# A change to a kernel

A Trainium2 kernel in raw Bass. Each change is traced through the code before it is run; then its result is given, and at the end why.

## The inputs

From the reference program:

~~~python
kernel_name = 'mk_macaron_d2_jaxref_r8_595ff7'
~~~

The reference program's inputs, by name, type and shape:

~~~text
L0_attn_x: float32 [4, 1024, 128]
L0_attn_Wq: float32 [128, 128]
L0_attn_Wk: float32 [128, 128]
L0_attn_Wv: float32 [128, 128]
L0_attn_Wo: float32 [128, 128]
L0_attn_norm_w: float32 [128]
L0_ffn_Wg: float32 [128, 8]
L0_ffn_W1: float32 [8, 128, 256]
L0_ffn_W2: float32 [8, 256, 128]
L1_attn_key_in: float32 [256, 4, 128]
L1_attn_value_in: float32 [256, 4, 128]
L1_attn_ln_g: float32 [128]
L1_attn_ln_b: float32 [128]
L1_attn_Wu: float32 [256, 128]
L1_attn_bu: float32 [256]
L1_attn_Wv: float32 [256, 128]
L1_attn_bv: float32 [256]
L1_attn_Wb: float32 [128, 128]
L1_attn_bb: float32 [128]
L1_attn_qqw: float32 [128]
L1_attn_qqb: float32 [128]
L1_attn_qkw: float32 [128]
L1_attn_qkb: float32 [128]
L1_attn_lqw: float32 [128]
L1_attn_lqb: float32 [128]
L1_attn_lkw: float32 [128]
L1_attn_lkb: float32 [128]
L1_attn_Wo: float32 [128, 256]
L1_attn_bo: float32 [128]
L1_attn_w_rel: float32 [127]
L1_ffn_Wr: float32 [8, 128]
L1_ffn_W1: float32 [8, 128, 512]
L1_ffn_b1: float32 [8, 512]
L1_ffn_W2: float32 [8, 512, 128]
L1_ffn_b2: float32 [8, 128]
~~~

## The kernel

This version passes the check below. Parts that the changes do not touch are left out, as marked.

~~~python
from contextlib import ExitStack
import concourse.bass as bass
from concourse import mybir
F32 = mybir.dt.float32
BF16 = mybir.dt.bfloat16
I32 = mybir.dt.int32
ALU = mybir.AluOpType
ACT = mybir.ActivationFunctionType
AX = mybir.AxisListType.X
ds = bass.ds
P = 128
E = 8
NMAX = 512
C_IDENT = 0
C_NEGMASK = 128
C_STRICT = 256
C_SAMEEXP = 384
C_RANK = 512
C_RESET = 520
C_END = 520 + 256
def program(nc, d, out):
    B, L, D = d["x"].shape
    T = B * L
    NT = T // P
    NS = T // NMAX
    TPS = NMAX // P
# ... lines 27 to 29 left out
    CAP = T // E
    EH = d["wuT"].shape[1]
    assert D == P and NT * E == 256 and EH == 2 * P and B == 4
    ctx = ExitStack()
    with ctx:
        def sb(name, shape, dt=F32):
            return ctx.enter_context(nc.sbuf_tensor(name, shape, dt))
        def sem(name):
            return ctx.enter_context(nc.semaphore(name))
        def sems(stage, *names):
            return {n: sem(f"{stage}_{n}") for n in names}
        class Signals(dict):
            def at(self, name, count):
                return self[name], self.base[name] + count
        kinds = {}
        def layer_sems(kind, totals):
            have = kinds.setdefault(kind, {})
            s = Signals()
            s.base = {}
            for n, total in totals.items():
                if n not in have:
                    have[n] = [sem(f"{kind}_{n}"), 0]
                s[n], s.base[n] = have[n]
                have[n][1] += total
            return s
        bank = [ctx.enter_context(nc.psum_tensor(f"bank{i}", [P, NMAX], F32)) for i in range(8)]
        x = sb("x", [P, NT, P])
        RW = P + 2
        rows = sb("rows", [P, NT, RW])
# ... lines 59 to 71 left out
        ones_bf = sb("ones_bf", [P, P], BF16)
        ones_f = sb("ones_f", [P, P])
# ... lines 74 to 82 left out
        BR = 96
        BW = P + F1 + 2 * EH
# ... lines 85 to 88 left out
        wqT, wkT, wvT, woT = (sb(n, [P, P]) for n in ("wqT_s", "wkT_s", "wvT_s", "woT_s"))
        wvh, wvl = sb("wvh", [P, P], BF16), sb("wvl", [P, P], BF16)
        normw = sb("normw", [P, 1])
        woTn = sb("woTn", [P, P])
        wuv = sb("wuv", [P, 2 * EH])
        wuvh, wuvl = sb("wuvh", [P, 2 * EH], BF16), sb("wuvl", [P, 2 * EH], BF16)
        wbT = sb("wbT_s", [P, P])
        wo1 = sb("wo1", [P, EH // P, P])
        cols = sb("cols", [P, 8])
        rot = sb("rot", [P, B, P])
        rotqk = sb("rotqk", [P, B, 2 * P])
        wrel = sb("wrel", [P, 4])
        bias10 = sb("bias10", [P, 10])
        bo_b = sb("bo_b", [P, P])
        stats = sb("stats", [P, NT, 6])
        mean = sb("mean", [P, NT])
        nwt = sb("nwt", [P, 8, NT])
        rt = sb("rt", [P, 12, NT * E])
        rotb = rt[0:1, 0:B, :]
        small = sb("small", [P, 6, NT])
        pT = rt[:, 10, :]
        pjunk = rt[:, 11, :]
        srch = sb("srch", [P, 24])
        thr_in = sb("thr_in", [E, 2, P])
        thr = sb("thr", [P, 2 * E])
        eqb = sb("eqb", [P, NT * E], BF16)
        W = 2 * P
        PAIRS = {1: T // W + E, 2: 2 * T // W + E}
        SLOT_TILES = {k: 2 * n for k, n in PAIRS.items()}
        CHUNK = 8
        CP = CHUNK // 2
        BODY = 2 * CP
        dest = sb("dest", [P, 2, NT], I32)
        slot_i = sb("slot_i", [P, 2, NT], I32)
        per_e = sb("per_e", [P, 6, E])
        per_ei = sb("per_ei", [P, 2, E], I32)
        starts = sb("starts", [1, 2, PAIRS[2]])
# ... lines 126 to 132 left out
        pr = sems("prep", "pool", "w0h", "w0l", "w1h", "w1l", "gla", "gau", "gau_mm", "rows")
# ... lines 134 to 139 left out
        def load_sync(sp):
# ... lines 141 to 154 left out
            for t, n in ((wuv[:, 0:EH], "wvT1"), (wuv[:, EH:2 * EH], "wuT"), (wbT[:], "wbT"), (cols[:, 0:7], "cols"),
                         (rot[:], "rot"), (wo1[:], "wo1")):
                sp.dma_start(t, d[n]).then_inc(ld["gau"], 16)
            sp.dma_start(wrel[:], d["wrel"].partition_broadcast(P)).then_inc(ld["gau"], 16)
            sp.dma_start(bo_b[:], d["bo"].partition_broadcast(P)).then_inc(ld["gau"], 16)
            sp.wait_ge(pr["w1l"], 1)
            for e in range(E):
                sp.dma_start(st_w2_1[:, e], d["w2_1"][e].rearrange("(c p) n -> p c n", p=P)).then_inc(ld["w1b"], 16)
        def load_pads(sp):
            for name, n in (("moe2", "pad1"), ("moe3", "pad2"), ("moe6", "pad2")):
                sp.dma_start(slots[name], d[n]).then_inc(ld["pad"], 16)
        def rows_pool(pool):
# ... lines 167 to 169 left out
            n = 0
            def done(ins):
                nonlocal n
                n += 1
                ins.then_inc(pr["rows"], 1)
                pool.wait_ge(pr["rows"], n)
            done(nc.gpsimd.memset(brows[:], 0.0))
            done(nc.gpsimd.memset(f, 0.0))
            for q in (0, 32, 64):
                pool.dma_start(f[q:q + E], d["brows"]).then_inc(ld["rows"], 16)
            pool.wait_ge(ld["rows"], 16 * 3)
            done(nc.gpsimd.tensor_copy(a, f))
            done(nc.gpsimd.tensor_tensor(f, f, a, ALU.subtract))
# ... lines 183 to 186 left out
        ROWS_DONE = 2 + 4 + 3
        LD_W0 = 16
        LD_W1 = 16 * 2
        LD_GAU = 16 * 8
        LD_GLA = 16 * 5
        def layernorm(src, dst, source_ready, gb=None, halves=True, turn=True):
            s = layer_sems("ln", dict(stat=NT, aggr=6, rsqrt=1 + RSQRT_STEPS, norm=NT, turned=NS * turn,
                                      copied=NS * turn * (1 + halves), low=NS * halves))
            s.update(begun=False, src=src, dst=dst, ready=source_ready, gb=gb, halves=halves, copies=2 if halves else 1)
            return s
        def inverse_sqrt(dve, chain, n0, value, res):
            t, y, a, b = (nwt[:, i, :] for i in range(1, 5))
            n = n0
            def done(ins):
                nonlocal n
                n += 1
                ins.then_inc(chain, 1)
                dve.wait_ge(chain, n)
            done(nc.vector.tensor_scalar(t.bitcast(I32), value.bitcast(I32), 1, None, ALU.logical_shift_right))
# ... lines 206 to 211 left out
        RSQRT_STEPS = 14
        def ln_stats(s, tiles):
            for t in tiles:
                nc.vector.bn_stats(stats[:, t, :], s["src"][:, t, :]).then_inc(s["stat"], 1)
        def ln_vector(dve, s):
# ... lines 217 to 224 left out
            nc.vector.tensor_tensor(sums, me, mo, ALU.add).then_inc(s["aggr"], 1)
            nc.vector.tensor_tensor(diff, me, mo, ALU.subtract).then_inc(s["aggr"], 1)
            nc.vector.tensor_tensor(msum, stats[:, :, 2], stats[:, :, 5], ALU.add).then_inc(s["aggr"], 1)
            dve.wait_ge(*s.at("aggr", 3))
# ... lines 229 to 235 left out
            for t in range(NT):
                nc.vector.tensor_scalar(dst[:, t, :], src[:, t, :], mean[:, t:t + 1], rs[:, t:t + 1],
                                        ALU.subtract, ALU.mult).then_inc(s["norm"], 1)
            if not s["halves"]:
                return
            for i in range(NS):
                dve.wait_ge(*s.at("copied", 2 * i + 2))
                o = slice(NMAX * i, NMAX * (i + 1))
                nc.vector.tensor_tensor(xl[:, o], xnT[:, o], xh[:, o], ALU.subtract).then_inc(s["low"], 1)
        def ln_tensor(pe, s, router=None):
            def logits(i):
                pe.wait_ge(*s.at("copied", s["copies"] * (i + 1)))
                for t in range(TPS * i, TPS * (i + 1)):
                    last = nc.tensor.matmul(bank[6][:, E * t:E * t + E], xnT[:, P * t:P * t + P], router,
                                            start=True, stop=True)
                return last
            for i in range(NS):
                pe.wait_ge(*s.at("norm", TPS * (i + 1)))
                if i >= 2:
                    pe.wait_ge(*s.at("copied", s["copies"] * (i - 1)))
                for j in range(TPS):
                    last = nc.tensor.transpose(bank[i % 2][:, P * j:P * (j + 1)], s["dst"][:, TPS * i + j, :], ident)
                last.then_inc(s["turned"], 1)
                if router is not None and i >= 2:
                    logits(i - 2)
            if router is not None:
                logits(NS - 2)
                return logits(NS - 1)
        def ln_scalar(act, s):
            for i in range(NS):
                act.wait_ge(*s.at("turned", i + 1))
                for t in (xnT, xh)[0:s["copies"]]:
                    o = t[:, NMAX * i:NMAX * (i + 1)]
                    if s["gb"]:
                        ins = nc.scalar.activation(o, bank[i % 2][:], ACT.Identity, bias=s["gb"][1], scale=s["gb"][0])
                    else:
                        ins = nc.scalar.activation(o, bank[i % 2][:], ACT.Identity)
                    ins.then_inc(s["copied"], 1)
        warm_sem = sem("table_warm")
        warmed = [0]
        def warm(act, function):
            warmed[0] += 1
            c = warmed[0]
            nc.scalar.activation(eps[:, c:c + 1], eps[:, 0:1], function).then_inc(warm_sem, 1)
        R_P, R_GT, R_SEL, R_PM, R_TOT, R_INC, R_A, R_B, R_C, R_D, R_K1 = range(11)
        def v3(i):
            return rt[:, i, :].rearrange("p (t e) -> p t e", e=E)
        def over_e(a):
            return a.unsqueeze(2).to_broadcast([P, NT, E])
        def over_t(a):
            return a.unsqueeze(1).to_broadcast([P, NT, E])
        RINGS = dict(xT=2, act=2, low=2, down=4, y=2)
        RING = 2
        SEARCH = 15
        SK = 5
        scattered = [sem(f"scattered{k}") for k in range(CHUNK)]
        loaded = [sem(f"loaded{b}") for b in range(B)]
        SCATTERS = [1]
        YSB = SLOT_TILES[2] * RW
        slots, ydram = {}, {}
        for name, k in (("moe0", 1), ("moe2", 1), ("moe3", 2), ("moe6", 2)):
            n = SLOT_TILES[k]
            slots[name] = nc.dram_tensor(f"slots_{name}", [n * P, RW], F32, kind="Internal").ap()
            ydram[name] = nc.dram_tensor(f"y_{name}", [k * T + n * P, P], F32, kind="Internal").ap()
            SCATTERS.append(SCATTERS[-1] + n // CHUNK)
        def moe(stage, ln, index, FC, w1, w2, wr, bias, top2):
            K, n = (2 if top2 else 1), SLOT_TILES[2 if top2 else 1]
            s = layer_sems("moe", dict(logits=1, exp=1, ptT=2 - K, count=(2 - K) * (SEARCH + 1), thr=2 - K,
# ... lines 304 to 320 left out
            def take(words):
                nonlocal o
                o += words
                return turned[:, o - words:o]
# ... lines 325 to 330 left out
        def moe_tensor(pe, s, weights=()):
            FC = s["FC"]
            router = bank[6]
            ln_tensor(pe, s["ln"], s["wr"]).then_inc(s["logits"], 1)
            if not s["top2"]:
                pe.wait_ge(*s.at("route", 5))
# ... lines 337 to 352 left out
                nc.tensor.matmul(router[:, 0:256], strict_bf[:], eqb[:], start=True, stop=True)
                nc.tensor.matmul(router[:, 256:512], ones_bf[:], eqb[:], start=True, stop=True).then_inc(s["prefix"], 1)
            pe.wait_ge(*s.at("placed", 1))
            nc.tensor.matmul(router[:, 0:256], strict_bf[:], eqb[:], start=True, stop=True)
            nc.tensor.matmul(router[:, 256:512], ones_bf[:], eqb[:], start=True, stop=True).then_inc(s["prefix"], 1)
            (w1h, w1l), (w2h, w2l) = s["w1"], s["w2"]
            pairs = s["pairs"]
# ... lines 360 to 362 left out
            def packed(c):
                return pe.value_load(pair_e[0:1, ds(c, 1)], min_val=0, max_val=E ** BODY - 1)
            def expert(packs, k):
                return pe.snap((packs[k // BODY] // E ** (k % BODY)) % E * (FC * P))
            def turn(t, k):
                if k % CP == 0:
                    pe.wait_ge(*s.at("split", t // CP + 1))
                pe.wait_ge(*s.at("xT", t + 1))
                o = bank[7 * (k % 2)][:].bitcast(BF16)
                for h in range(2):
                    for j in range(2):
                        last = nc.tensor.transpose(o[:, W * h + P * j:W * h + P * j + P],
                                                   s["xs"][:, h, k // CP % 2, 2 * (k % CP) + j, :], ident_bf[:])
                last.then_inc(s["turned"], 1)
# ... lines 377 to 431 left out
        def moe_scalar(act, s, meanwhile=lambda: None):
            FC = s["FC"]
            act.wait_ge(*s.at("route", 2))
            nc.scalar.activation(rt[:, R_A, :], rt[:, R_B, :], ACT.Exp).then_inc(s["exp"], 1)
            meanwhile()
            warm(act, ACT.Gelu)
            act.wait_ge(*s.at("placed", 3))
            with act.Fori(0, s["pairs"] // 4) as four:
                for k in range(4):
                    t, r = 4 * four + k, k % 2
                    act.wait_ge(*s.at("up", t + 1))
                    act.wait_ge(*s.at("low", t + 1))
                    act.wait_ge(*s.at("down", t + 1))
                    for i in range(FC // 2):
                        o = slice(NMAX * i, NMAX * (i + 1))
                        nc.scalar.activation(s["h32"][:, r, o], bank[1 + 2 * r + i][:], ACT.Gelu)
                        last = nc.scalar.activation(s["hh"][:, k, o], bank[1 + 2 * r + i][:], ACT.Gelu)
                    last.then_inc(s["act"], 1)
        ROUTE_SEARCH = 7
        def moe_vector(dve, s, meanwhile=lambda: None, next_ln=None):
            FC, chain = s["FC"], s["route"]
            n = 0
            def done(ins):
                nonlocal n
                n += 1
                ins.then_inc(chain, 1)
                dve.wait_ge(chain, n)
# ... lines 459 to 470 left out
            def first_largest(value, maximum, onehot, sc_a, sc_b):
                done(nc.vector.tensor_reduce(maximum, v3(value), AX, ALU.max))
                done(nc.vector.tensor_tensor(v3(sc_a), v3(value), over_e(maximum), ALU.is_equal))
                done(nc.vector.tensor_tensor(v3(sc_b), v3(sc_a), over_t(rank_w), ALU.mult))
                done(nc.vector.tensor_reduce(small[:, 5, :], v3(sc_b), AX, ALU.max))
                done(nc.vector.tensor_tensor(v3(onehot), v3(sc_b), over_e(small[:, 5, :]), ALU.is_equal))
            def prefix_sums(ready):
                dve.wait_ge(*s.at("prefix", ready))
                tot = rt[:, R_TOT, :]
                done(nc.vector.tensor_copy(tot.rearrange("p (e t) -> p e t", e=E),
                                           bank[6][:, 256:512].rearrange("p (t e) -> p e t", e=E)))
                done(nc.vector.tensor_tensor_scan(rt[:, R_INC, :], reset, tot, 0.0, ALU.mult, ALU.add))
                done(nc.vector.tensor_tensor(rt[:, R_A, :], rt[:, R_INC, :], tot, ALU.subtract))
                done(nc.vector.tensor_tensor(v3(R_B), rt[:, R_A, :].rearrange("p (e t) -> p t e", e=E),
                                             bank[6][:, 0:256].rearrange("p (t e) -> p t e", e=E), ALU.add))
# ... lines 486 to 501 left out
                nc.vector.tensor_copy(pT, bank[7][:, 0:256]).then_inc(s["cols"], 1)
# ... lines 503 to 565 left out
            def columns(k, tiles):
                nc.vector.tensor_copy(rows[:, tiles, P].bitcast(I32), dest[:, k, tiles])
                nc.vector.tensor_copy(rows[:, tiles, P + 1], gates[k][:, tiles]).then_inc(s["cols"], 1)
# ... lines 569 to 583 left out
            def split(c):
                dve.wait_ge(*s.at("rows", 16 * c + 16))
                src = s["in"][:, ds(CHUNK * c, CHUNK), 0:P]
                h, l = (s["xs"][:, i, ds(c % 2, 1)].squeeze(1) for i in range(2))
                nc.vector.tensor_copy(h, src).then_inc(chain, 1)
                dve.wait_ge(chain, c + (n + 1))
                nc.vector.tensor_tensor(l, src, h, ALU.subtract).then_inc(s["split"], 1)
            def copy_turned(t, k):
                dve.wait_ge(*s.at("turned", t + 1))
                if k >= 2:
                    dve.wait_ge(*s.at("up", t - 1))
                nc.vector.tensor_copy(s["xT_t"][:, k % 2], bank[7 * (k % 2)][:].bitcast(BF16)[:, 0:2 * W])\
                    .then_inc(s["xT"], 1)
            def low(t, k):
                r = k % 2
                dve.wait_ge(*s.at("act", t + 1 + RING))
                nc.vector.tensor_tensor(s["hl"][:, k % 4], s["h32"][:, r], s["hh"][:, k % 4], ALU.subtract)\
                    .then_inc(s["low"], 1)
            def finish(t, k):
                dve.wait_ge(*s.at("down", t + 1 + RINGS["down"]))
                for j in range(2):
                    slot, tile = 2 * (k % CP) + j, 2 * t + j
                    dve.wait_ge(scattered[slot], 16 * (s["before"] + t // CP))
                    nc.vector.tensor_copy(out_idx[:, slot:slot + 1], s["in"][:, ds(tile, 1), P].bitcast(I32))
                    last = nc.vector.tensor_scalar(s["ysb"][:, slot], bank[5 + k % 2][:, P * j:P * j + P],
                                                   s["in"][:, ds(tile, 1), P + 1], None, ALU.mult)
                last.then_inc(s["y"], 1)
# ... lines 611 to 633 left out
            for b in range(B):
                tb = slice(NT // B * b, NT // B * (b + 1))
                for k in range(s["K"]):
                    dve.wait_ge(loaded[b], s["y_before"] + 16 * s["K"])
                    ins = nc.vector.tensor_tensor(x[:, tb], x[:, tb], s["ybuf"][:, k, tb], ALU.add)
                    if k < s["K"] - 1:
                        ins.then_inc(s["cols"], 1)
                        dve.wait_ge(*s.at("cols", 1 + B + b + 1))
                ins.then_inc(s["comb"], 1)
                if next_ln:
                    dve.wait_ge(*s.at("comb", b + 1))
# ... lines 645 to 647 left out
        def moe_sync(sp, s, place_free=()):
# ... lines 649 to 652 left out
            for c in range(s["tiles"] // CHUNK):
                sp.dma_start(s["in"][:, CHUNK * c:CHUNK * (c + 1), :],
                             s["slots"].rearrange("(t p) r -> p t r", p=P)[:, CHUNK * c:CHUNK * (c + 1), :])\
                    .then_inc(s["rows"], 16)
                sp.wait_ge(*s.at("rows", 16 * c + 16))
            for k in range(CHUNK):
                sp.wait_ge(scattered[k], 16 * (s["before"] + s["tiles"] // CHUNK))
            for b in range(B):
                tb = slice(NT // B * b, NT // B * (b + 1))
# ... lines 662 to 664 left out
        def moe_pool(pool, s):
            pool.wait_ge(ld["pad"], s["pads"])
            cols = 1 if s["top2"] else 2
            for k in range(s["K"]):
                for t in range(NT):
                    g = t // (NT // B)
                    if t == 0 or (k == 1 and t % (NT // B) == 0):
                        pool.wait_ge(*s.at("cols", cols + k * (1 + g)))
                    nc.gpsimd.indirect_dma_start(
                        out=s["slots"], out_offset=bass.IndirectOffsetOnAxis(ap=slot_i[:, k, t:t + 1], axis=0),
                        in_=rows[:, t, :], in_offset=None).then_inc(s[f"sent{g}"], 16)
            with pool.Fori(0, s["tiles"] // CHUNK) as c:
                for k in range(CHUNK):
                    t = CHUNK * c + k
                    if k % 2 == 0:
                        pool.wait_ge(*s.at("y", CP * c + k // 2 + 1 + RING))
                        column = CP * c + k // 2 + CP * (s["before"] - 1)
                        nc.gpsimd.tensor_copy(pool_junk[:, ds(column, 1)], ones_bf[:, 0:1])
                    nc.gpsimd.indirect_dma_start(
                        out=s["ydram"], out_offset=bass.IndirectOffsetOnAxis(ap=out_idx[:, k:k + 1], axis=0),
                        in_=s["ysb"][:, k], in_offset=None).then_inc(scattered[k], 16)
        CH = NT // B
        HALF = P // 2
# ... lines 688 to 702 left out
        def gla_tensor(pe, ln):
            pe.wait_ge(*ln.at("copied", 2 * NS))
            pe.wait_ge(*ln.at("low", NS))
            pe.wait_ge(pr["gla"], 4)
            for i in range(NS):
# ... lines 708 to 710 left out
            A, KV, O, DS, Y, FB = (bank[0], bank[1]), (bank[2], bank[3]), bank[4], bank[5], bank[6], bank[7]
            pe.wait_ge(gl["qcopied"], NS + 2)
            def keys(half):
                pe.wait_ge(gl["fused"], half + 1)
                nc.tensor.matmul(FB[:], wkT[:], xnT[:, ds(NMAX * half, NMAX)], start=True, stop=True).then_inc(gl["f"], 1)
            def batch(b, last):
                def stage1(i):
# ... lines 718 to 729 left out
                def stage2(i):
                    n = CH * b + i
                    tok = ds(2 * NMAX * b + P * i, P)
                    pe.wait_ge(gl["act1"], n + 3)
                    pe.wait_ge(gl["state"], n + 1)
                    nc.tensor.matmul(DS[:, 0:P], ga["kt"][:, i % 2], ga["v"][:, i % 2], start=True, stop=True)\
                        .then_inc(gl["update"], 1)
                    pe.wait_ge(gl["am"], n + 3)
                    pe.wait_ge(gl["act2"], n + 1)
                    nc.tensor.matmul(O[:, 0:P], ga["v"][:, i % 2], ga["am"][:, i % 2], start=True, stop=False)
                    state = ga["S"][:, i % 2] if i > 0 else ga["zero"]
                    nc.tensor.matmul(O[:, 0:P], state, ga["qT"][:, tok], start=False, stop=True).then_inc(gl["st2"], 1)
                def stage3(i):
                    n = CH * b + i
                    pe.wait_ge(gl["act2"], n + 2)
                    pe.wait_ge(gl["ycopied"], n + 1)
                    nc.tensor.matmul(Y[:, 0:P], ga["oT"][:, i % 2], woTn[:], start=True, stop=True)
                    nc.tensor.matmul(Y[:, P:P + 1], ga["sq"][:, i % 2], ones_f[:, 0:1], start=True, stop=True)\
                        .then_inc(gl["y"], 1)
# ... lines 749 to 761 left out
            batch(B - 1, True)
        def gla_scalar(act, ln):
            warm(act, ACT.Silu)
            for i in range(NS):
# ... lines 766 to 769 left out
            def decay(half, k):
                act.wait_ge(gl["f"], half + 1)
                act.wait_ge(gl["scaled"], half + 1)
                nc.scalar.activation(ga["f"][:, k], bank[7][:], ACT.Sigmoid).then_inc(gl["fused"], 1)
                act.wait_ge(gl["fused"], half + 2)
                nc.scalar.activation(ga["a"][:, k], ga["f"][:, k], ACT.Sigmoid).then_inc(gl["a"], 1)
            def batch(b, last):
                def copy1(i):
                    n = CH * b + i
                    act.wait_ge(gl["st1"], n + 1)
                    act.wait_ge(gl["st2"], n + 1)
                    nc.scalar.activation(ga["kt"][:, i % 2], bank[2 + i % 2][:, 0:P], ACT.Copy)
                    nc.scalar.activation(ga["v"][:, i % 2], bank[2 + i % 2][:, P:2 * P], ACT.Copy)\
                        .then_inc(gl["act1"], 1)
                def copy2(i):
                    n = CH * b + i
                    act.wait_ge(gl["st2"], n + 3)
                    act.wait_ge(gl["y"], n + 1)
                    nc.scalar.activation(ga["oT"][:, i % 2], bank[4][:, 0:P], ACT.Copy)
                    nc.scalar.activation(ga["sq"][:, i % 2], bank[4][:, 0:P], ACT.Square).then_inc(gl["act2"], 1)
                def copy3(i):
                    n = CH * b + i
                    act.wait_ge(gl["y"], n + 3)
                    nc.scalar.activation(gy[:, ds(n, 1), :], bank[6][:, 0:P].unsqueeze(1), ACT.Copy)
                    nc.scalar.activation(ga["ss"][:, ds(n, 1)], bank[6][:, P:P + 1], ACT.Copy)\
                        .then_inc(gl["ycopied"], 1)
# ... lines 796 to 809 left out
        def gla_pool(pool):
            c, r, f, kn = (ga[n] for n in ("c", "r", "f", "k"))
            for b in range(B):
                for k in range(2):
                    half = 2 * b + k
                    q = ga["qT"][:, NMAX * half:NMAX * (half + 1)]
                    pool.wait_ge(gl["products"], half + 1)
                    nc.gpsimd.tensor_tensor(q, q, c[:, k], ALU.mult).then_inc(gl["chain"], 1)
                    nc.gpsimd.tensor_scalar(kn[:, k], f[:, k], 1.0, 1.0, ALU.subtract, ALU.mult).then_inc(gl["chain"], 1)
                    pool.wait_ge(gl["inverses"], half + 1)
                    pool.wait_ge(gl["chain"], 3 * half + 2)
                    nc.gpsimd.tensor_tensor(kn[:, k], kn[:, k], r[:, k], ALU.mult).then_inc(gl["chain"], 1)
                    pool.wait_ge(gl["chain"], 3 * half + 3)
                    first = lambda v: v.rearrange("p (j h f) -> p j h f", h=2, f=HALF)[:, :, 0]
                    middle = lambda v: first(v)[:, :, HALF - 1:HALF].to_broadcast([P, TPS, HALF])
                    q1, k1 = first(q), first(kn[:, k])
                    nc.gpsimd.tensor_tensor(q1, q1, middle(r[:, k]), ALU.mult)
                    nc.gpsimd.tensor_tensor(k1, k1, middle(c[:, k]), ALU.mult).then_inc(gl["scaled"], 1)
        def gla_vector(dve, ln):
            for i, (q, v) in enumerate((("qcopied", 2), ("fused", 1), ("scaled", 2), ("act1", 2), ("am", 2), ("state", 1),
                                        ("act2", 1), ("st2", 2), ("y", 2), ("ycopied", 1))):
# ... lines 831 to 837 left out
            dve.wait_ge(pr["gla"], 2)
            nc.vector.tensor_tensor(wvl[:], wvT[:], wvh[:], ALU.subtract).then_inc(pr["gla"], 1)
            nc.vector.tensor_scalar(woTn[:], woT[:], normw[:, 0:1], None, ALU.mult).then_inc(pr["gla"], 1)
            def products(half, k, states):
                dve.wait_ge(gl["a"], half + 1)
                dve.wait_ge(gl["state"], states)
                for h in range(NMAX // HALF):
                    seg = slice(HALF * h, HALF * h + HALF)
                    last = nc.vector.tensor_tensor_scan(c[:, k, seg], a[:, k, seg], ga["zero"][:, 0:HALF], 1.0,
                                                        ALU.mult, ALU.add)
                last.then_inc(gl["products"], 1)
            def inverses(half, k):
                dve.wait_ge(gl["products"], half + 1)
                nc.vector.reciprocal(r[:, k], c[:, k]).then_inc(gl["inverses"], 1)
            def batch(b, last):
                def mask(i):
                    n = CH * b + i
                    A, am = bank[i % 2], ga["am"][:, i % 2]
                    dve.wait_ge(gl["st1"], n + 1)
                    dve.wait_ge(gl["st2"], n + 1)
                    nc.vector.tensor_tensor(am[0:HALF], A[0:HALF, 0:P], negmask[0:HALF], ALU.mult)
                    nc.vector.tensor_tensor(am[HALF:P, HALF:P], A[HALF:P, HALF:P], negmask[HALF:P, HALF:P],
                                            ALU.mult).then_inc(gl["am"], 1)
                def state(i):
# ... lines 862 to 867 left out
                    dve.wait_ge(gl["state"], n + 1)
                    nc.vector.tensor_tensor(ga["tmp"][:, i % 2], cur, bank[5][:, 0:P], ALU.subtract).then_inc(gl["dve"], 1)
                    dve.wait_ge(gl["dve"], n + 1)
                    dve.wait_ge(gl["st2"], n + 2)
                    nc.vector.tensor_scalar(ga["S"][:, (i + 1) % 2], ga["tmp"][:, i % 2], e2, e1, ALU.mult, ALU.mult)\
# ... lines 873 to 881 left out
                    if i % 4 == 0:
                        products(half, k, CH * b + i + 1)
                    elif i % 4 == 1:
                        inverses(half, k)
            products(0, 0, 1)
            inverses(0, 0)
            with dve.Fori(0, B - 1) as b:
                batch(b, False)
            batch(B - 1, True)
            ms, rs = nwt[:, 0, :], nwt[:, 5, :]
            dve.wait_ge(gl["ycopied"], NT + 1)
            nc.vector.tensor_scalar(ms, ga["ss"][:], 1.0 / P, 1e-6, ALU.mult, ALU.add).then_inc(gl["rs"], 1)
            dve.wait_ge(gl["rs"], 1)
            inverse_sqrt(dve, gl["rs"], 1, ms, rs)
            for t in range(NT):
                nc.vector.scalar_tensor_tensor(x[:, t, :], gy[:, t, :], rs[:, t:t + 1], x[:, t, :], ALU.mult, ALU.add)\
                    .then_inc(gl["add"], 1)
        NJ = L // P
        au = sems("gau", "b", "bs", "uvp", "uv", "qkp", "qkc", "dve", "z", "zt", "ztc", "o", "add", "rb")
        uv = arena[:, 0:4096].rearrange("p (k n f) -> p k n f", k=2, n=B)
        qk = arena[:, 4096:6144].rearrange("p (k n f) -> p k n f", k=2, n=B)
        bs = arena[:, 6144:7168].rearrange("p (k f) -> p k f", k=2)
        z = arena[:, 7168:9216].rearrange("p (k n f) -> p k n f", k=2, n=B)
        zT = arena[:, 9216:10240].rearrange("p (n c f) -> p n c f", n=B, c=2)
        junk = arena[:, 10240:11520].rearrange("p (a f) -> p a f", a=10)
        x2n = arena[:, 0:4096].rearrange("p (t f) -> p t f", f=P)
        kern = sb("kern", [P, 4, 10])
        OFF = [0, 1, 3, 6]
        def gau_pool(pool, ln):
            pool.wait_ge(ld["gau"], LD_GAU)
            for n in range(B):
                for i in range(2):
                    nc.gpsimd.tensor_scalar(rotqk[:, n, P * i:P * i + P], rot[:, n, :], cols[:, 3 + i:4 + i], 0.0,
                                            ALU.mult, ALU.add).then_inc(pr["gau"], 1)
                nc.gpsimd.tensor_copy(bias10[:, OFF[n]:OFF[n] + n + 1], wrel[:, 3 - n:4]).then_inc(pr["gau"], 1)
            nc.gpsimd.tensor_copy(wuvh[:], wuv[:]).then_inc(pr["gau"], 1)
            pool.wait_ge(pr["gau"], 13)
            nc.gpsimd.tensor_tensor(wuvl[:], wuv[:], wuvh[:], ALU.subtract).then_inc(pr["gau"], 1)
        def gau_shortcut(pool, ln):
            pool.wait_ge(*ln.at("norm", NT))
            nc.gpsimd.tensor_tensor(x[:], x[:], xn[:], ALU.add).then_inc(pr["gau_mm"], 1)
            pool.wait_ge(pr["gau_mm"], 1)
            nc.gpsimd.tensor_tensor(x[:], x[:], bo_b[:].unsqueeze(1).to_broadcast([P, NT, P]), ALU.add)\
                .then_inc(pr["gau_mm"], 1)
        def gau_tensor(pe, ln):
            pe.wait_ge(pr["gau"], 14)
            for n in range(B):
                for i in range(2):
                    last = nc.tensor.matmul(bank[2 + n // 2][0:1, 256 * (n % 2) + P * i:256 * (n % 2) + P * i + P],
                                            cols[:, 5 + i:6 + i], rot[:, n, :], start=True, stop=True)
            last.then_inc(au["rb"], 1)
            pe.wait_ge(*ln.at("low", NS))
            def front(j, par):
                pe.wait_ge(au["bs"], j + 1)
                xs = xnT.rearrange("p (n j f) -> p j n f", n=B, f=P)[:, ds(j, 1)]
                nc.tensor.matmul(bank[0][:], wbT[:], xs, start=True, stop=True).then_inc(au["b"], 1)
                for n in range(B):
                    ps = bank[1 + n % 2][:]
                    tok = ds(P * j + L * n, P)
                    pe.wait_ge(au["uv"], B * j + n + 1)
                    nc.tensor.matmul(ps, ones_bf[0:BR, 0:P], uvrows[:], start=True, stop=False)
                    nc.tensor.matmul(ps, xh[:, tok], wuvh[:], start=False, stop=False)
                    nc.tensor.matmul(ps, xl[:, tok], wuvh[:], start=False, stop=False)
                    nc.tensor.matmul(ps, xh[:, tok], wuvl[:], start=False, stop=True).then_inc(au["uvp"], 1)
                pe.wait_ge(au["bs"], j + 2)
                for n in range(B):
                    if n % 2 == 0:
                        pe.wait_ge(au["qkc"], 2 * j + n // 2 + 1)
                    ps = bank[3 + n // 2][:, 256 * (n % 2):256 * (n % 2) + 256]
                    nc.tensor.matmul(ps, ones_f[0:1, :], rotb[:, n, :], start=True, stop=False)
                    last = nc.tensor.matmul(ps, bs[:, par, P * n:P * n + P], rotqk[:, n, :], start=False, stop=True)
                    if n % 2:
                        last.then_inc(au["qkp"], 1)
            def back(j, par):
                pe.wait_ge(au["z"], j + 3)
                pe.wait_ge(au["ztc"], j + 1)
                for n in range(B):
                    for c in range(2):
                        o = 256 * (n % 2) + P * c
                        last = nc.tensor.transpose(bank[5 + n // 2][:, o:o + P], z[:, par, n, P * c:P * c + P], ident)
                last.then_inc(au["zt"], 1)
                pe.wait_ge(au["ztc"], j + 2)
                pe.wait_ge(au["add"], j + 1)
                for n in range(B):
                    for c in range(2):
                        last = nc.tensor.matmul(bank[7][:, P * n:P * n + P], zT[:, n, c], wo1[:, c, :],
                                                start=(c == 0), stop=(c == 1))
                last.then_inc(au["o"], 1)
            pe.wait_ge(au["rb"], 3)
            front(0, 0)
            with pe.Fori(0, NJ // 2 - 1) as pair:
                j = 2 * pair
                front(j + 1, 1)
                back(j, 0)
                front(j + 2, 0)
                back(j + 1, 1)
            front(NJ - 1, 1)
            back(NJ - 2, 0)
            back(NJ - 1, 1)
        def gau_scalar(act, ln):
            warm(act, ACT.Silu)
            act.wait_ge(au["rb"], 1)
            for i in range(2):
                nc.scalar.activation(rotb[:, 2 * i:2 * i + 2, :], bank[2 + i][0:1, :].rearrange("p (a f) -> p a f", a=2),
                                     ACT.Copy).then_inc(au["rb"], 1)
            def front(j, par):
                act.wait_ge(au["b"], j + 1)
                nc.scalar.activation(bs[:, par], bank[0][:], ACT.Silu, bias=cols[:, 2:3]).then_inc(au["bs"], 1)
                act.wait_ge(au["z"], j + 1)
                for n in range(B):
                    act.wait_ge(au["uvp"], B * j + n + 1)
                    nc.scalar.activation(uv[:, par, n], bank[1 + n % 2][:], ACT.Silu).then_inc(au["uv"], 1)
                for h in range(2):
                    act.wait_ge(au["qkp"], 2 * j + h + 1)
                    nc.scalar.activation(qk[:, par, 2 * h:2 * h + 2], bank[3 + h][:].rearrange("p (a f) -> p a f", a=2),
                                         ACT.Copy).then_inc(au["qkc"], 1)
            def back(j, par):
                act.wait_ge(au["zt"], j + 3)
                act.wait_ge(au["o"], j + 1)
                for h in range(2):
                    last = nc.scalar.activation(zT[:, 2 * h:2 * h + 2],
                                                bank[5 + h][:].rearrange("p (a c f) -> p a c f", a=2, c=2), ACT.Copy)
                last.then_inc(au["ztc"], 1)
            front(0, 0)
            with act.Fori(0, NJ // 2 - 1) as pair:
                j = 2 * pair
                front(j + 1, 1)
                back(j, 0)
                front(j + 2, 0)
                back(j + 1, 1)
            front(NJ - 1, 1)
            back(NJ - 2, 0)
            back(NJ - 1, 1)
        def gau_vector(dve, ln):
# ... lines 1016 to 1020 left out
            STEPS = 9
            def front(j, par):
                at = j * STEPS
                dve.wait_ge(au["qkc"], 2 * j + 4)
                for n in range(B):
                    for m in range(n + 1):
                        i = OFF[n] + m
                        last = nc.vector.tensor_tensor_reduce(
                            out=junk[:, i], in0=qk[:, par, n, 0:P], in1=qk[:, par, m, P:2 * P], scale=1.0, scalar=0.0,
                            op0=ALU.mult, op1=ALU.add, accum_out=qk10[:, i:i + 1])
                last.then_inc(au["dve"], 1)
                dve.wait_ge(au["dve"], at + 1)
                nc.vector.scalar_tensor_tensor(t, qk10, 1.0 / 64, bias10[:], ALU.mult, ALU.add).then_inc(au["dve"], 1)
                dve.wait_ge(au["dve"], at + 2)
                nc.vector.tensor_scalar(r, t, 0.0, None, ALU.max).then_inc(au["dve"], 1)
                dve.wait_ge(au["dve"], at + 3)
                nc.vector.tensor_tensor(kk, r, r, ALU.mult).then_inc(au["dve"], 1)
                dve.wait_ge(au["dve"], at + 4)
                dve.wait_ge(au["uv"], B * j + B + 2)
                dve.wait_ge(au["zt"], j + 1)
                for m in range(B):
                    for n in range(m, B):
                        i = OFF[n] + m
                        v, w, zn = uv[:, par, m, 0:EH], kk[:, i:i + 1], z[:, par, n]
                        if m == 0:
                            last = nc.vector.tensor_scalar(zn, v, w, None, ALU.mult)
                        else:
                            last = nc.vector.scalar_tensor_tensor(zn, v, w, zn, ALU.mult, ALU.add)
                    last.then_inc(au["dve"], 1)
                    dve.wait_ge(au["dve"], at + 5 + m)
                nc.vector.tensor_tensor(z[:, par], z[:, par], uv[:, par, :, EH:2 * EH], ALU.mult).then_inc(au["z"], 1)
                nc.vector.memset(credit[:, 31:32], 0.0).then_inc(au["dve"], 1)
                dve.wait_ge(au["dve"], at + 9)
            def back(j, par):
                dve.wait_ge(au["o"], j + 2)
                xj = x[:].rearrange("p (n j) f -> p j n f", n=B)[:, ds(j, 1)]
                nc.vector.tensor_tensor(xj, xj, bank[7][:].rearrange("p (j n f) -> p j n f", j=1, n=B), ALU.add)\
                    .then_inc(au["add"], 1)
# ... lines 1059 to 1085 left out
        def _(sp):
            load_sync(sp)
            moe_sync(sp, moe0, [(pr["w0l"], 2)])
            load_pads(sp)
            moe_sync(sp, moe2)
            moe_sync(sp, moe3)
            moe_sync(sp, moe6)
            for b in range(B):
                sp.wait_ge(*moe6.at("comb", b + 1))
                sp.dma_start(out[b].rearrange("(a p) n -> p a n", p=P), x[:, NT // B * b:NT // B * (b + 1)])\
                    .then_inc(stored, 16)
            sp.wait_ge(stored, 16 * B)
        @block.gpsimd
        def _(pool):
            nc.gpsimd.memset(ones_bf[:], 1.0).then_inc(pr["pool"], 1)
            nc.gpsimd.memset(ones_f[:], 1.0).then_inc(pr["pool"], 1)
            nc.gpsimd.memset(eps[:], 0.5).then_inc(pr["pool"], 1)
            for e in range(E):
                pool.dma_start(st_w2_0[:, e], d["w2_0"][e].rearrange("(c p) n -> p c n", p=P)).then_inc(scattered[e], 16)
            pool.wait_ge(ld["consts"], 32)
            nc.gpsimd.tensor_copy(strict_bf[:], consts[:, C_STRICT:C_STRICT + P]).then_inc(pr["pool"], 1)
            nc.gpsimd.tensor_copy(ident_bf[:], ident).then_inc(pr["pool"], 1)
            for i, (st, hi, lo, q, v) in enumerate(((st_w1_1, w1h1, w1l1, ld["w1"], LD_W1),
                                                    (st_w2_1, w2h1, w2l1, ld["w1b"], 16 * E))):
                pool.wait_ge(q, v)
                nc.gpsimd.tensor_copy(hi[:], st).then_inc(pr["w1h"], 1)
                pool.wait_ge(pr["w1h"], i + 1)
                nc.gpsimd.tensor_tensor(lo[:], st, hi[:], ALU.subtract).then_inc(pr["w1l"], 1)
            moe_pool(pool, moe0)
            gla_pool(pool)
            rows_pool(pool)
            gau_pool(pool, ln4)
            moe_pool(pool, moe2)
            moe_pool(pool, moe3)
            gau_shortcut(pool, ln4)
            moe_pool(pool, moe6)
        @block.vector
        def _(dve):
            for b in range(B):
                dve.wait_ge(loaded[b], 16)
                ln_stats(ln0, range(NT // B * b, NT // B * (b + 1)))
            ln0["begun"] = True
            ln_vector(dve, ln0)
            def low_halves():
                dve.wait_ge(pr["w0h"], 2)
                nc.vector.tensor_tensor(w1l0[:], st_w1_0, w1h0[:], ALU.subtract).then_inc(pr["w0l"], 1)
                nc.vector.tensor_tensor(w2l0[:], st_w2_0, w2h0[:], ALU.subtract).then_inc(pr["w0l"], 1)
                dve.wait_ge(pr["w0l"], 2)
            moe_vector(dve, moe0, low_halves, next_ln=ln1)
            ln_vector(dve, ln1)
            dve.wait_ge(pr["w1l"], 2)
            gla_vector(dve, ln1)
            ln_vector(dve, ln2)
            dve.wait_ge(pr["rows"], ROWS_DONE)
            moe_vector(dve, moe2, next_ln=ln3)
            ln_vector(dve, ln3)
# ... lines 1142 to 1147 left out
        @block.scalar
        def _(act):
            act.wait_ge(pr["pool"], 5)
            ln_scalar(act, ln0)
            def high_halves():
                act.wait_ge(ld["w0"], LD_W0)
                for e in range(E):
                    act.wait_ge(scattered[e], 16)
                nc.scalar.activation(w1h0[:], st_w1_0, ACT.Copy).then_inc(pr["w0h"], 1)
                nc.scalar.activation(w2h0[:], st_w2_0, ACT.Copy).then_inc(pr["w0h"], 1)
            moe_scalar(act, moe0, high_halves)
            ln_scalar(act, ln1)
            gla_scalar(act, ln1)
            ln_scalar(act, ln2)
            moe_scalar(act, moe2)
            ln_scalar(act, ln3)
            moe_scalar(act, moe3)
            act.wait_ge(ld["gau"], LD_GAU)
            ln_scalar(act, ln5)
            gau_scalar(act, ln5)
            ln_scalar(act, ln6)
            moe_scalar(act, moe6)
        @block.tensor
        def _(pe):
            pe.wait_ge(ld["consts"], 32)
            moe_tensor(pe, moe0, [(pr["w0l"], 2)])
            ln_tensor(pe, ln1)
            gla_tensor(pe, ln1)
            moe_tensor(pe, moe2)
            pe.wait_ge(pr["w1l"], 2)
            pe.wait_ge(ld["w1"], LD_W1)
            pe.wait_ge(pr["rows"], ROWS_DONE)
            moe_tensor(pe, moe3)
            ln_tensor(pe, ln5)
            gau_tensor(pe, ln5)
            moe_tensor(pe, moe6)
def kernel(**inputs):
    import numpy as np
    import concourse.bacc as bacc
    from concourse.bass_utils import run_bass_kernel_spmd as run
    a = {k: np.asarray(v) for k, v in inputs.items()}
    c = np.ascontiguousarray
    f = np.float32
    k = np.arange(P)
    consts = np.zeros((P, C_END), f)
    consts[:, C_IDENT:C_IDENT + P] = np.eye(P, dtype=f)
    consts[:, C_NEGMASK:C_NEGMASK + P] = -(k[:, None] <= k[None, :]).astype(f)
    consts[:, C_STRICT:C_STRICT + P] = (k[:, None] < k[None, :]).astype(f)
    consts[:, C_SAMEEXP:C_SAMEEXP + P] = (k[:, None] % E == k[None, :] % E).astype(f)
    consts[:, C_RANK:C_RANK + E] = (E - np.arange(E)).astype(f)[None]
    consts[:, C_RESET:C_RESET + 256] = (np.arange(256) % 32 != 0).astype(f)[None]
    half = P // 2
    inv = (f(10000.0) ** (-np.arange(half, dtype=f) / f(half))).astype(f)
    rot = np.zeros((P, 4, P), f)
# ... lines 1202 to 1205 left out
        rot[i, n, i] = co
# ... lines 1207 to 1209 left out
    T = a['L0_attn_x'].shape[0] * a['L0_attn_x'].shape[1]
    NT = T // P
    dest = (k[:, None, None] + P * np.arange(NT)[None, None] + T * np.arange(2)[None, :, None]).astype(np.int32)
    def pad(choices):
        n = (choices * NT + 2 * E) * P
        r = np.zeros((n, P + 2), f)
        r[:, P] = (choices * T + np.arange(n, dtype=np.int32)).view(f)
        return r
    uv = np.concatenate([a['L1_attn_bv'], a['L1_attn_bu']])
# ... lines 1219 to 1240 left out
    for name, v in arrays.items():
        v = c(v)
        feed[f"in_{name}"] = v
        d[name] = nc.dram_tensor(f"in_{name}", v.shape, mybir.dt.from_np(v.dtype), kind="ExternalInput").ap()
    shape = arrays["x"].shape
    out = nc.dram_tensor("out_x", shape, F32, kind="ExternalOutput").ap()
# ... lines 1247 to 1249 left out
~~~

## The check

Each version is built for the chip and then run in the instruction-level simulator with its race detector on. The run must end, and the outputs must be finite and agree with the reference within bounds. A version can fail by a data race, a semaphore race, a deadlock, NaN or inf, wrong values, a read of memory that it has not written, or a refusal by the build. The simulator fills memory that was never written with NaN and refuses most reads of bytes that still belong to an earlier tile.

## Change 1, to the kernel above

~~~diff
--- before.py
+++ after.py
@@ -104,7 +104,10 @@
         mean = sb("mean", [P, NT])
         nwt = sb("nwt", [P, 8, NT])
         rt = sb("rt", [P, 12, NT * E])
-        rotb = rt[0:1, 0:B, :]
+        rot_rows = rt[0:BR, 0:2, :].rearrange("p a b -> p (a b)").bitcast(BF16)
+        rot_f = rt[0:BR, 2:6, :].rearrange("p a b -> p (a b)")
+        rot_hi = rt[0:BR, 8:10, :].rearrange("p a b -> p (a b)").bitcast(BF16)
+        rot_sel = sb("rot_sel", [P, 2, BR])
         small = sb("small", [P, 6, NT])
         pT = rt[:, 10, :]
         pjunk = rt[:, 11, :]
@@ -897,7 +900,7 @@
                 nc.vector.scalar_tensor_tensor(x[:, t, :], gy[:, t, :], rs[:, t:t + 1], x[:, t, :], ALU.mult, ALU.add)\
                     .then_inc(gl["add"], 1)
         NJ = L // P
-        au = sems("gau", "b", "bs", "uvp", "uv", "qkp", "qkc", "dve", "z", "zt", "ztc", "o", "add", "rb")
+        au = sems("gau", "b", "bs", "uvp", "uv", "qkp", "qkc", "dve", "z", "zt", "ztc", "o", "add", "rb", "rows")
         uv = arena[:, 0:4096].rearrange("p (k n f) -> p k n f", k=2, n=B)
         qk = arena[:, 4096:6144].rearrange("p (k n f) -> p k n f", k=2, n=B)
         bs = arena[:, 6144:7168].rearrange("p (k f) -> p k f", k=2)
@@ -914,22 +917,44 @@
                     nc.gpsimd.tensor_scalar(rotqk[:, n, P * i:P * i + P], rot[:, n, :], cols[:, 3 + i:4 + i], 0.0,
                                             ALU.mult, ALU.add).then_inc(pr["gau"], 1)
                 nc.gpsimd.tensor_copy(bias10[:, OFF[n]:OFF[n] + n + 1], wrel[:, 3 - n:4]).then_inc(pr["gau"], 1)
+            nc.gpsimd.memset(rot_sel[:], 0.0).then_inc(pr["gau"], 1)
+            pool.wait_ge(pr["gau"], 13)
+            for i in range(2):
+                nc.gpsimd.tensor_copy(rot_sel[:, i].rearrange("p (q f) -> p q f", q=3)[:, :, 0],
+                                      cols[:, 5 + i:6 + i].to_broadcast([P, 3])).then_inc(pr["gau"], 1)
             nc.gpsimd.tensor_copy(wuvh[:], wuv[:]).then_inc(pr["gau"], 1)
-            pool.wait_ge(pr["gau"], 13)
+            pool.wait_ge(pr["gau"], 16)
             nc.gpsimd.tensor_tensor(wuvl[:], wuv[:], wuvh[:], ALU.subtract).then_inc(pr["gau"], 1)
+        def gau_rows(pool):
+            n = 0
+            def done(ins):
+                nonlocal n
+                n += 1
+                ins.then_inc(au["rows"], 1)
+                pool.wait_ge(au["rows"], n)
+            pool.wait_ge(au["rb"], 3)
+            done(nc.gpsimd.tensor_copy(rot_hi, rot_f))
+            done(nc.gpsimd.tensor_copy(rot_rows[0:32], rot_hi[0:32]))
+            done(nc.gpsimd.tensor_tensor(rot_f, rot_f, rot_hi, ALU.subtract))
+            done(nc.gpsimd.tensor_copy(rot_hi, rot_f))
+            done(nc.gpsimd.tensor_copy(rot_rows[32:64], rot_hi[32:64]))
+            done(nc.gpsimd.tensor_tensor(rot_f, rot_f, rot_hi, ALU.subtract))
+            done(nc.gpsimd.tensor_copy(rot_rows[64:BR], rot_f[64:BR]))
+        GAU_ROWS = 7
         def gau_shortcut(pool, ln):
             pool.wait_ge(*ln.at("norm", NT))
             nc.gpsimd.tensor_tensor(x[:], x[:], xn[:], ALU.add).then_inc(pr["gau_mm"], 1)
             pool.wait_ge(pr["gau_mm"], 1)
             nc.gpsimd.tensor_tensor(x[:], x[:], bo_b[:].unsqueeze(1).to_broadcast([P, NT, P]), ALU.add)\
                 .then_inc(pr["gau_mm"], 1)
-        def gau_tensor(pe, ln):
-            pe.wait_ge(pr["gau"], 14)
+        def gau_bias(pe):
+            pe.wait_ge(pr["gau"], 17)
             for n in range(B):
                 for i in range(2):
-                    last = nc.tensor.matmul(bank[2 + n // 2][0:1, 256 * (n % 2) + P * i:256 * (n % 2) + P * i + P],
-                                            cols[:, 5 + i:6 + i], rot[:, n, :], start=True, stop=True)
+                    last = nc.tensor.matmul(bank[2 + n // 2][0:BR, 256 * (n % 2) + P * i:256 * (n % 2) + P * i + P],
+                                            rot_sel[:, i, :], rot[:, n, :], start=True, stop=True)
             last.then_inc(au["rb"], 1)
+        def gau_tensor(pe, ln):
             pe.wait_ge(*ln.at("low", NS))
             def front(j, par):
                 pe.wait_ge(au["bs"], j + 1)
@@ -948,7 +973,7 @@
                     if n % 2 == 0:
                         pe.wait_ge(au["qkc"], 2 * j + n // 2 + 1)
                     ps = bank[3 + n // 2][:, 256 * (n % 2):256 * (n % 2) + 256]
-                    nc.tensor.matmul(ps, ones_f[0:1, :], rotb[:, n, :], start=True, stop=False)
+                    nc.tensor.matmul(ps, ones_bf[0:BR, 0:P], rot_rows[:, 2 * P * n:2 * P * (n + 1)], start=True, stop=False)
                     last = nc.tensor.matmul(ps, bs[:, par, P * n:P * n + P], rotqk[:, n, :], start=False, stop=True)
                     if n % 2:
                         last.then_inc(au["qkp"], 1)
@@ -967,7 +992,7 @@
                         last = nc.tensor.matmul(bank[7][:, P * n:P * n + P], zT[:, n, c], wo1[:, c, :],
                                                 start=(c == 0), stop=(c == 1))
                 last.then_inc(au["o"], 1)
-            pe.wait_ge(au["rb"], 3)
+            pe.wait_ge(au["rows"], GAU_ROWS)
             front(0, 0)
             with pe.Fori(0, NJ // 2 - 1) as pair:
                 j = 2 * pair
@@ -978,12 +1003,12 @@
             front(NJ - 1, 1)
             back(NJ - 2, 0)
             back(NJ - 1, 1)
+        def gau_scalar_bias(act):
+            act.wait_ge(au["rb"], 1)
+            for i in range(2):
+                nc.scalar.activation(rot_f[:, NMAX * i:NMAX * (i + 1)], bank[2 + i][0:BR, :], ACT.Copy).then_inc(au["rb"], 1)
         def gau_scalar(act, ln):
             warm(act, ACT.Silu)
-            act.wait_ge(au["rb"], 1)
-            for i in range(2):
-                nc.scalar.activation(rotb[:, 2 * i:2 * i + 2, :], bank[2 + i][0:1, :].rearrange("p (a f) -> p a f", a=2),
-                                     ACT.Copy).then_inc(au["rb"], 1)
             def front(j, par):
                 act.wait_ge(au["b"], j + 1)
                 nc.scalar.activation(bs[:, par], bank[0][:], ACT.Silu, bias=cols[:, 2:3]).then_inc(au["bs"], 1)
@@ -1117,6 +1142,7 @@
             gau_pool(pool, ln4)
             moe_pool(pool, moe2)
             moe_pool(pool, moe3)
+            gau_rows(pool)
             gau_shortcut(pool, ln4)
             moe_pool(pool, moe6)
         @block.vector
@@ -1163,6 +1189,7 @@
             ln_scalar(act, ln3)
             moe_scalar(act, moe3)
             act.wait_ge(ld["gau"], LD_GAU)
+            gau_scalar_bias(act)
             ln_scalar(act, ln5)
             gau_scalar(act, ln5)
             ln_scalar(act, ln6)
@@ -1178,6 +1205,7 @@
             pe.wait_ge(ld["w1"], LD_W1)
             pe.wait_ge(pr["rows"], ROWS_DONE)
             moe_tensor(pe, moe3)
+            gau_bias(pe)
             ln_tensor(pe, ln5)
             gau_tensor(pe, ln5)
             moe_tensor(pe, moe6)
~~~

### Trace

1. Hunks in order.
- (a) `rotb` on `rt[0:1, 0:B, :]` is replaced by views of `rt` `[128, 12, 256]` fp32: `rot_rows` (slots 0:2, bf16), `rot_f` (slots 2:6, fp32), `rot_hi` (slots 8:10, bf16), all on partitions 0:96. A new tensor `rot_sel` `[P, 2, 96]` is added.
- (b) `au` gains the semaphore `rows`.
- (c) `gau_pool` gains a memset and two copies, and its wait goes from 13 to 13 plus 16. New `gau_rows` has seven Pool instructions. `gau_bias` is split from `gau_tensor`, waits for 17, and writes `bank[2]`, `bank[3]` on partitions 0:96.
- (d) In `front`, the bias matmul takes `ones_bf[0:BR, 0:P]` and a `rot_rows` slice.
- (e) `pe.wait_ge(au["rb"], 3)` becomes `pe.wait_ge(au["rows"], GAU_ROWS)`.
- (f) `gau_scalar_bias` is split from `gau_scalar`.
- (g) The calls are placed: Pool after `moe3`, ACT after `moe3` and before `ln5`, PE after `moe3` and before `ln5`.

2. Views. `BR = 96` is assigned before `rt`, so the name exists. Slots 0:2 hold 512 fp32 words, which are 1024 bf16 elements. `rot_f` has 4 * 256 = 1024 fp32. `rot_hi` has 1024 bf16. The three slot ranges are disjoint, and each merges contiguously before the bitcast. The last slice, n = 3, is `rot_rows[:, 768:1024]`, which is in bounds. `rot_sel` adds 2 * 96 * 4 = 768 bytes per partition. The total cannot be formed from the printed lines, and the growth is small.

3. Count of `pr["gau"]`. The loop over n gives 4 * (2 + 1) = 12 and the memset gives 13. `pool.wait_ge(pr["gau"], 13)` therefore covers the memset before the copies overwrite its bytes. The copies give 14 and 15, `wuvh` gives 16, and the wait for 16 covers `wuvh` before it is read. `wuvl` gives 17. PE waits for 17, so `rot_sel`, `rotqk`, `wuvh` and `wuvl` are complete. Any wait at the old value 14 in the omitted lines of `gau_vector` cannot be checked. The DVE's visible operand from this group is `bias10`, whose last write is within the first 12.

4. `rot_sel` operands. `rot_sel[:, i]` is `[128, 96]`; q = 3 gives f = 32, and `[:, :, 0]` is `[128, 3]` at columns 0, 32 and 64. The source `cols[:, 5 + i:6 + i]` is `[128, 1]` broadcast to `[128, 3]`. `cols[:, 0:7]` is loaded under `ld["gau"]`, which is waited for at 16 * 8 with eight DMAs (six in the loop, plus `wrel` and `bo_b`). Columns 5 and 6 are both inside 0:7.

5. `gau_bias` matmul. The stationary operand is `[128, 96]` fp32, the moving one `[128, 128]` fp32, and the output is 96 partitions by 128 columns. For n = 3, i = 1 the columns are 256 + 128 to 512 of `bank[3]`, the end of the bank. Rows 0, 32 and 64 receive the bias product; all others receive finite zeros. Each output is its own start/stop group, so clearing the bank's bits at the next start costs nothing.

6. Does the earlier position on PE collide with ACT still reading banks 2 and 3 for `moe3`? ACT reads `bank[1 + 2 * r + i]`, hence banks 1 to 4. `last.then_inc(s["act"], 1)` follows those reads, DVE `low` waits for `act`, and the down product consumes `hl`, made by `low`. The down code is partly left out, but its product for the last pair needs that `hl`. It precedes `gau_bias` on PE. DVE `finish` reads banks 5 and 6 only. `ln_tensor(ln5)` then uses banks 0 and 1 (`bank[i % 2]`), with no overlap with ACT's read of banks 2 and 3.

7. Semaphore `rb`. PE adds 1, ACT waits for 1 and adds 2, and Pool waits for 3. No visible wait accepts a different mix. PE previously waited for `rb` 3 before `front` rewrote bank 2 (uv for n = 1) and bank 3 (qk). That wait is gone. It is replaced by `rows` >= 7, and Pool increments `rows` only after `pool.wait_ge(au["rb"], 3)`. Both ACT reads have therefore completed before `front(0, 0)` on PE.

8. Is `rt` still live when ACT writes `rot_f`, now before `ln5`? Routing on DVE ends most steps with `done`, which waits for the instruction's completion. `split` comes later on DVE, and its output feeds PE's `turn` through `s["split"]`. PE reaches `gau_bias` only after those. ACT's write waits for `rb` 1, so it follows all visible routing reads and writes of slots 0 to 10. DVE may still be in `finish`, the combination, or `ln4`/`ln5` at that time; visibly these use `s["in"]`, `x`, `ybuf`, `stats`, `mean` and `nwt`, not `rt`. Some lines of `ln_vector` and `moe` are left out, so their scratch placement is unseen.

9. `gau_rows` by hand.
- 1: hi = bf16(f) on partitions 0:96.
- 2: rows[0:32] = hi.
- 3: f = f - hi.
- 4: hi = bf16(f).
- 5: rows[32:64] = hi.
- 6: f = f - hi.
- 7: rows[64:96] = bf16(f).
Each is followed by its own wait for completion, so the rule the Trainium skill gives in its GPSIMD Engine Reference, that consecutive Pool instructions are not a barrier between cores, is satisfied. The count is 7, equal to `GAU_ROWS`. All operands are in SBUF; Pool touches no PSUM. Starts 0, 32 and 64 match between source and destination. Every byte of `rot_f` was written by ACT: halves 0:512 and 512:1024.

10. Values. Partition 0 carries the high part, 32 the middle, 64 the low, because all three started with the same bias. A ones matmul over K = 96 sums them, and the other partitions are zero. Three bf16 parts hold roughly the fp32 mantissa, so precision stays near that of the fp32 row. The column order is unchanged: bank n // 2, half n % 2, goes to `rot_f` offset 256 n, and the slice for n starts at `2 * P * n`.

11. The qk group. A bf16 matmul with `start=True` covers 256 columns on all 128 output partitions, then a fp32 matmul accumulates. The PSUM page of the Trainium skill keys accumulation to the written bits, not to the input type, and the output stays fp32. The n = 1 start clears the bank's bits after group n = 0 has stopped, and columns are disjoint. The closing fact is that both n = 0 matmuls precede the n = 1 start on PE.

12. Deadlock question. Pool enters `gau_rows` after `moe3`'s scatters, waiting for PE and ACT. PE's `gau_bias` needs `pr["gau"]` 17, produced before `moe2`. ACT needs only `rb` 1 and the `gau` loads. Neither waits for `gau_shortcut`, which follows on Pool. A DVE wait for the shortcut delays neither `gau_bias` nor `gau_scalar_bias`, which stand ahead of `ln5` on their queues. No cycle forms.

13. End of life. `moe6` writes `rt` on DVE after logits, which PE issues after the last `front(NJ - 1, 1)`. MATMULs complete in program order, so the reads of `rot_rows` are over. Pool's last use of `rot_f` and `rot_hi` precedes PE's `rows` wait.

14. Weighing. No printed line gives a fault. The riskiest new access is the early ACT write of `rot_f` over `rt` slots 2:6; `act.wait_ge(au["rb"], 1)` behind PE's finished `moe3` work closes it for all visible users. The remainder is scratch placement in omitted lines and 768 bytes of space. The forecast is a pass.

Verdict before the run: it passes the check (chance of passing: 86 in 100).

### Result

The version failed with a data race.

~~~text
RaceCondition: Serialization hazard (Pool instruction with Q7 core 2 reading SBUF partitions 32-47 then Pool instruction with Q7 core 0 reading SBUF partitions 32-47): the earlier instruction completes at semaphore $119 >= 368 and engine Pool has only waited for $119 >= 352 when the current instruction issues; two Q7 cores both reading, or both writing, the same 16 SBUF partitions at the same time can corrupt data and hang the Pool engine (seen on trn2 hardware). Make the Pool engine wait for the earlier instruction's completion before it issues the current one.
Earlier instruction:
I-929 :  PL DMACopy out=[dt.float32@y_moe3_set:[[128, 18432], [1, 128]]] in=[dt.float32@arena_set+10400:[[11520, 128], [1, 128]], dt.int32@out_idx_set:[[8, 128], [1, 1]], R[Pool_last_index_927]] queue=qPoolDynamic mode=Copy oob_is_err=True cce_op=AluOpType.bypass single_packet=False ant_dge_precooked=False  update:S[scattered0]+=16
Current instruction:
I-992 :  PL TensorCopy wait:S[gau_rows]>=4 out=[dt.bfloat16@rt_set+196608:[[6144, 32], [1, 1024]]] in=[dt.bfloat16@rt_set+200704:[[6144, 32], [1, 1024]]]  update:S[gau_rows]++1
~~~

## Trying a fix

The hazard is between Q7 cores, not over one tensor. I-929 is the last `moe3` scatter on `scattered[0]`. It reads `out_idx` from partition 0, so core 2 serves partitions 32-47. I-992 is the fifth `gau_rows` step, `rot_rows[32:64]` from `rot_hi[32:64]`; it starts at partition 32, so core 0 serves partitions 32-47. Layers before `moe3` leave 13 counts, and 80 tiles / 8 add 10, so the last scatter ends at 16 * 23 = 368. Pool's last `y` wait inherits only the DVE wait 16 * (13 + 39 // 4) = 352. `done` waits on `au["rows"]`, never on a scatter. The added copies from 32 and 64 set this off. Pool has to wait for all eight final scatter counts; one wait group at the head of `gau_rows` covers both copies.

~~~diff
--- before.py
+++ after.py
@@ -926,5 +926,5 @@
             pool.wait_ge(pr["gau"], 16)
             nc.gpsimd.tensor_tensor(wuvl[:], wuv[:], wuvh[:], ALU.subtract).then_inc(pr["gau"], 1)
-        def gau_rows(pool):
+        def gau_rows(pool, s):
             n = 0
             def done(ins):
@@ -933,4 +933,6 @@
                 ins.then_inc(au["rows"], 1)
                 pool.wait_ge(au["rows"], n)
+            for k in range(CHUNK):
+                pool.wait_ge(scattered[k], 16 * (s["before"] + s["tiles"] // CHUNK))
             pool.wait_ge(au["rb"], 3)
             done(nc.gpsimd.tensor_copy(rot_hi, rot_f))
@@ -1143,5 +1145,5 @@
             moe_pool(pool, moe2)
             moe_pool(pool, moe3)
-            gau_rows(pool)
+            gau_rows(pool, moe3)
             gau_shortcut(pool, ln4)
             moe_pool(pool, moe6)
~~~

Each of the eight waits asks for 368, the count that `moe_sync` already expects, before any copy starts at partition 32 or 64. All the scatters were issued earlier on Pool, so no cycle arises, and `moe6` increments follow the waits. `done` separates the seven steps and the work behind them. The remaining risk is a hidden fault: left-out lines may use `rt` slots or an old `pr["gau"]` count. That risk is modest, so a pass is likely. Chance of passing: 85 in 100.

The patched version passed the check.

The pass confirms that Pool lacked the completion counts of `moe3`'s last scatters, and the patch cures that with the whole change kept; the patched version was not run on a chip. It orders slightly more than needed: the first four `gau_rows` calls start at partition 0 and could have overlapped the scatters' completion. The waits could stand just before `rot_rows[32:64]`. Of the 13 counts that stand before `moe3`, the layers `moe0` and `moe2` leave twelve; the first one comes from the load of `w2_0`, which also increments `scattered`. No hidden fault showed behind the first.

## Why change 1 failed

The deciding rule comes from the message, and the hazard is real on trn2: two Q7 cores must not both read, or both write, the same 16 partitions while the earlier Pool instruction may still run, and the cores count from the operand's start partition. `pool.wait_ge(au["rb"], 3)` brings no scatter count that helps. Before the change, `gau_shortcut` came next; its operands start at partition 0, where both maps agree, and it waits for `norm`.

The trace in hindsight. Step 9 went wrong. It wrote "Starts 0, 32 and 64 match between source and destination" and "Each is followed by its own wait for completion", then held the Pool core rule satisfied. The `done` waits order the seven new calls among themselves, not after the scatters before them. The scatter loop of `moe3` before them was not compared, nor was it asked which core serves partition 32 when an operand starts there.

Step 12 said Pool enters `gau_rows` "after `moe3`'s scatters", which holds for issue only. `.then_inc(scattered[k], 16)` has, for the last chunk, no Pool wait behind it in `moe_pool` that covers its count, and the final waits, `sp.wait_ge(scattered[k], ...)`, stand on SP. The printed lines show the missing wait, so step 14's "No printed line gives a fault" was false as well.

To carry over. When two Pool instructions, indirect DMAs included, start at different partitions, work out which Q7 core serves each group of 16 partitions in both. Where different cores both read, or both write, the same group, check that a Pool wait, direct or inherited through other engines' waits, or an explicit drain covers the earlier instruction's full completion, because issue order does not separate them.
